# Destination of the elementwise result in the row-maximum sweeps (VectorE scores-plus-bias reduction)

A Trainium2 kernel in raw Bass, reviewed for correctness before it was run.

## The reference

~~~python
import numpy as np
import jax
import jax.numpy as jnp
def _softmax(x, axis=-1):
    return jax.nn.softmax(x, axis=axis)
def _gelu(x):
    return jax.nn.gelu(x, approximate=True)
def _silu(x):
    return jax.nn.silu(x)
def _sigmoid(x):
    return jax.nn.sigmoid(x)
def _layernorm(x, axis=-1, eps=1e-5):
    m = jnp.mean(x, axis=axis, keepdims=True)
    v = jnp.var(x, axis=axis, keepdims=True)
    return (x - m) / jnp.sqrt(v + eps)
def _scatter_add(tgt, idx, src, axis=0):
    return tgt.at[idx].add(src)
def _segment_sum(src, seg, n):
    return jax.ops.segment_sum(src, seg, n)
kernel_name = 'mk_adj_preln_d2_adj_128_7e5ce6'
def setup_inputs(seed: int = 0):
    np.random.seed(seed)
    _w = jnp.asarray
    def _rec_inputs():
        import jax
        import jax.numpy as jnp
        _gk = jax.random.key(seed)
        x = -0.000929 + 1 * jax.random.normal(jax.random.fold_in(_gk, 1), (3327, 128), jnp.float32)
        _w = (1.0 + jnp.arange(3327, dtype=jnp.float32)) ** -0.5
        _w = _w / _w.mean()
        _pij = jnp.clip(0.00120228 * _w[:, None] * _w[None, :], 0.0, 1.0)
        _a = jax.random.uniform(jax.random.fold_in(_gk, 2), (3327, 3327)) < _pij
        _a = jnp.logical_or(_a, jnp.eye(3327, dtype=bool))
        _af = _a.astype(jnp.float32)
        _af = _af * jax.random.uniform(jax.random.fold_in(_gk, 3), (3327, 3327), jnp.float32, 0.05, 1)
        adj = _af
        return x, adj
    x, adj = _rec_inputs()
    def _L0_gnn_setup():
        import jax, jax.numpy as jnp
        import numpy as np
        N = 8192
        F = 128
        key = jax.random.key(seed)
        k1, k2, k3 = jax.random.split(key, 3)
        x = jax.random.normal(k1, (N, F), dtype=jnp.float32)
        adj = jax.random.uniform(k2, (N, N), dtype=jnp.float32)
        limit = float(np.sqrt(6.0 / (F + F)))
        weight = jax.random.uniform(k3, (F, F), dtype=jnp.float32, minval=-limit, maxval=limit)
        return {'x': x, 'adj': adj, 'weight': weight}
    _L0_gnn_all = _L0_gnn_setup()
    _L0_gnn_in = {k: v for k, v in _L0_gnn_all.items() if k in ('weight', )}
    del _L0_gnn_all
    def _L1_gnn_setup():
        import jax, jax.numpy as jnp
        import numpy as np
        N = 1024
        D = 128
        H = 8
        key = jax.random.key(seed)
        ks = jax.random.split(key, 7)
        s = (D * H) ** (-0.5)
        return {'x': jax.random.normal(ks[0], (N, D), dtype=jnp.float32), 'spatial_encoding': jax.random.normal(ks[1], (N, N), dtype=jnp.float32), 'edge_encoding': jax.random.normal(ks[2], (N, N), dtype=jnp.float32), 'Wq': jax.random.normal(ks[3], (D * H, D), dtype=jnp.float32) * s, 'Wk': jax.random.normal(ks[4], (D * H, D), dtype=jnp.float32) * s, 'Wv': jax.random.normal(ks[5], (D * H, D), dtype=jnp.float32) * s, 'Wo': jax.random.normal(ks[6], (D, D * H), dtype=jnp.float32) * s}
    _L1_gnn_all = _L1_gnn_setup()
    _L1_gnn_in = {k: v for k, v in _L1_gnn_all.items() if k in ('Wq', 'Wk', 'Wv', 'Wo', )}
    del _L1_gnn_all
    return {
        "x": x,
        "adj": adj,
        "L0_gnn_weight": _L0_gnn_in["weight"],
        "L1_gnn_Wq": _L1_gnn_in["Wq"],
        "L1_gnn_Wk": _L1_gnn_in["Wk"],
        "L1_gnn_Wv": _L1_gnn_in["Wv"],
        "L1_gnn_Wo": _L1_gnn_in["Wo"],
    }
def reference(x, adj, L0_gnn_weight, L1_gnn_Wq, L1_gnn_Wk, L1_gnn_Wv, L1_gnn_Wo):
    import jax
    import jax.numpy as jnp
    def _L0_gnn_ref(x, adj, weight):
        import jax, jax.numpy as jnp
        import numpy as np
        N = 8192
        F = 128
        n = adj.shape[0]
        adj_hat = adj + jnp.eye(n, dtype=adj.dtype)
        deg = jnp.sum(adj_hat, axis=1)
        d_inv_sqrt = (deg + 1e-08) ** (-0.5)
        support = d_inv_sqrt[:, None] * adj_hat * d_inv_sqrt[None, :]
        out = jnp.matmul(jnp.matmul(support, x), weight)
        return jax.nn.relu(out)
    def _L1_gnn_ref(x, spatial_encoding, edge_encoding, Wq, Wk, Wv, Wo):
        import jax, jax.numpy as jnp
        import numpy as np
        N = 1024
        D = 128
        H = 8
        n, d = x.shape
        h = Wq.shape[0] // d
        scale = d ** (-0.5)
        q = (x @ Wq.T).reshape(d, n, h)
        k = (x @ Wk.T).reshape(d, n, h)
        v = (x @ Wv.T).reshape(d, n, h)
        a = jnp.einsum('dnh,dmh->dnm', q, k) * scale
        a = a + spatial_encoding + edge_encoding
        a = jax.nn.softmax(a, axis=2)
        out = jnp.einsum('dnm,dmh->dnh', a, v)
        out = out.reshape(n, h * d)
        return out @ Wo.T
    h = jnp.maximum(_layernorm(x, axis=-1), 0.0)
    x = x + _L0_gnn_ref(h, adj, L0_gnn_weight)
    h = jnp.maximum(_layernorm(x, axis=-1), 0.0)
    x = x + _L1_gnn_ref(h, adj, adj, L1_gnn_Wq, L1_gnn_Wk, L1_gnn_Wv, L1_gnn_Wo)
    return x
_drawn_inputs = setup_inputs
def setup_inputs(seed=0):
    import zlib
    import numpy as np
    out = dict(_drawn_inputs(seed))
    spreads = {}
    factors = {'L1_gnn_Wq': 8.0, 'L1_gnn_Wk': 8.0, 'L1_gnn_Wv': 6.345, 'L1_gnn_Wo': 8.0}
    for name, (base, spread) in spreads.items():
        noise = np.random.default_rng([zlib.crc32(name.encode()), seed]).standard_normal(out[name].shape)
        drawn = base * np.exp(spread * noise) if base else spread * noise
        out[name] = jnp.asarray(drawn.astype(out[name].dtype))
    for name, factor in factors.items():
        out[name] = (out[name] * factor).astype(out[name].dtype)
    return out
~~~

## The kernel before

This version passed the check below.

Parts that the change does not touch are left out, as marked.

~~~python
import concourse.bass as bass
from concourse import mybir
from contextlib import ExitStack
def graph_layers_kernel(nc, x, adj, w0, wq, wk, wv, wo, out):
    fp32 = mybir.dt.float32
    fp16 = mybir.dt.float16
    ACT = mybir.ActivationFunctionType
    ALU = mybir.AluOpType
    AX = mybir.AxisListType
    N, F = x.shape
    P = 128
    NT = (N + P - 1) // P
    NP = NT * P
    LAST = N - (NT - 1) * P
    H = wq.shape[0] // F
    HEADS = F
    GH = 8
    NG = HEADS // GH
    WB = 416
    HW = WB // 2
    NBL = NP // WB
    XC = 416
    XB = 64
    XG = 13
    LEAD = 184
    EU = 160
    XT = 7
    RB = 3
    ORDER = ("xy01v", "0xy1v", "0x1y", "x0y1v", "x01yv", "v0xy1v", "x01y", "0vxy1", "0xy1v", "0xy1V", "0xy1", "0xyV1")
    HELD = 14
    FIRST = 24
    LATER = (1, 0, 1)
    AK = 12
    QR = 8
    PIECES = ((0, 9), (9, 18), (18, 26))
    KR = 52
    XR = 40
    GP = NP * P
    HALF_SCALE = float(F) ** -0.5 / 2
    MAX_STEP = 64.0
    FAR = -1.0e30
    LOW = -3.0e38
    EPS = 1e-5
    def dram(name, shape, dt):
        return nc.dram_tensor(name, shape, dt)
    tail_t = dram("adj_tail", (NP, 2 * XC), fp32)
    last_t = dram("adj_last", (P, NP), fp32)
    adjT_t = dram("adj_by_key", (NP, NP), fp32)
    q_t = dram("q_planes", (4 * H, GP), fp16)
    k_t = dram("k_planes", (2 * H, GP), fp16)
    v_t = dram("v_rows", (NP, H * P), fp32)
    m_t = dram("maxima", (3, 4, GH, NP), fp16)
    oh_t = dram("out_planes", (H + 1, GP), fp32)
    adj_tail, adj_last, adjT, v_rows = tail_t.ap(), last_t.ap(), adjT_t.ap(), v_t.ap()
    x1_t = dram("x_after_0", (NP, F), fp32)
    x1_rows = x1_t.ap().rearrange("(t p) f -> p t f", p=P)
    adjT_cols = adjT.rearrange("(t p) n -> p t n", p=P)
    def by_head(t, rows):
        return bass.AP(t, 0, [[GP, rows], [N, HEADS], [1, NP]])
    q_heads, k_heads = by_head(q_t, 4 * H), by_head(k_t, 2 * H)
    k_pairs = k_heads.rearrange("r (a b) m -> r a b m", b=2)
    q_pairs = q_heads.rearrange("r (a b) m -> r a b m", b=2)
    m_pairs = m_t.ap().rearrange("g r (a b) m -> g r a b m", b=2)
    v_heads = bass.AP(v_t, 0, [[H, NP], [N * H, HEADS], [1, H]]).rearrange("(t p) d h -> p t d h", p=P)
    o_heads = bass.AP(oh_t, 0, [[GP, H + 1], [N, HEADS], [1, N]])
    def by_row(t, rows):
        return t.ap().rearrange("r (i b) -> i r b", b=P)
    q_rows, k_rows, oh_rows = by_row(q_t, 4 * H), by_row(k_t, 2 * H), by_row(oh_t, H + 1)
    ds = bass.ds
    def identity(pool, tile, n, ready, done):
        pool.memset(tile, 0.0).then_inc(ready, 1)
        wait(pool, ready, 1)
        pool.affine_select(out=tile, in_=tile, compare_op=ALU.not_equal, fill=1.0, base=0,
                           pattern=[[-1, n]], channel_multiplier=1).then_inc(done, 1)
    top = ExitStack()
    gate = {}
    def wait(eng, sem, value):
        eng.wait_ge(sem, value)
        if not isinstance(value, int):
            eng.sem_inc(gate[0], 1)
    with top:
        gate[0] = top.enter_context(nc.semaphore("s_gate"))
        def open_(ctx):
            return (lambda n, s, d: ctx.enter_context(nc.sbuf_tensor(n, s, d)),
                    lambda n, s, d: ctx.enter_context(nc.psum_tensor(n, s, d)),
                    lambda n: ctx.enter_context(nc.semaphore(n)))
        with ExitStack() as shared:
            sb, pb, sem = open_(shared)
            mq = [sb(f"mq{i}", [P, GH, 2 * P], fp16) for i in range(3)]
            mk = [sb(f"mk{i}", [P, GH, XC], fp16) for i in range(3)]
            adj_row = [sb(f"adj_row{i}", [P, 2 * XC], fp32) for i in range(4)]
            m_part = [sb(f"m_part{i}", [P, 4, 2 * GH], fp32) for i in range(2)]
            m_full = [sb(f"m_full{i}", [P, 2 * GH], fp32) for i in range(2)]
            m_neg = sb("m_neg", [P, 2 * GH], fp32)
            m_pln = [sb(f"m_pln{i}", [P, 2, 4, GH], fp16) for i in range(2)]
            m_tr = sb("m_tr", [P, 2, 32], fp16)
            X = [pb(f"X{i}", [P, 2, 512], fp32) for i in range(2)]
            s_mq = [sem(f"s_mq{i}") for i in range(3)]
            s_mk = [sem(f"s_mk{i}") for i in range(3)]
            s_ar = [sem(f"s_ar{i}") for i in range(4)]
            s_x = [sem(f"s_x{i}") for i in range(2)]
            s_t = sem("s_t")
            s_pc = sem("s_pc")
            s_mp = sem("s_mp")
            s_mr = sem("s_mr")
            s_tr = sem("s_tr")
            s_st = sem("s_st")
            s_mx = sem("s_mx")
            OFF = (0, 3, 6)
            SPAN = 3 * NBL * NT * 4
            END = NBL * NT * 4
            def max_bias(sp, x, gi):
                c, t = gi // 2, gi % 2
                rows, cols = slice(x * 256 + t * P, x * 256 + (t + 1) * P), slice(c * 2 * XC, (c + 1) * 2 * XC)
                src = adj_last[:, cols] if 2 * x + t == NT - 1 else adj[rows, cols] if c < 3 else adj_tail[rows, :]
                sp.dma_start(adj_row[gi % 4][:], src).then_inc(s_ar[gi % 4], 16)
            def max_queries(sp, g, x, buf):
                cols = slice(x * 256, (x + 1) * 256)
                for rg in range(2):
                    base = 64 * rg
                    sp.dma_start(mq[buf][base:base + 8, :, :], q_heads[0:8, ds(g * GH, GH), cols]).then_inc(s_mq[buf], 16)
                    sp.dma_start(mq[buf][base + 8:base + 24, :, :], q_heads[0:16, ds(g * GH, GH), cols]).then_inc(s_mq[buf], 16)
            def max_keys(sp, g, c, buf):
                for rg in range(2):
                    base = 64 * rg
                    cols = slice((2 * c + rg) * XC, (2 * c + rg + 1) * XC)
                    sp.dma_start(mk[buf][base:base + 16, :, :], k_heads[0:16, ds(g * GH, GH), cols]).then_inc(s_mk[buf], 16)
                    sp.dma_start(mk[buf][base + 16:base + 24, :, :], k_heads[0:8, ds(g * GH, GH), cols]).then_inc(s_mk[buf], 16)
            def store_maxima(sp, third, x):
                for a in range(4):
                    dst = bass.AP(m_t, third * 4 * GH * NP + x * 256 + a * 32, [[NP, 4 * GH], [P, 2], [1, 32]])
                    sp.dma_start(dst, m_tr[32 * a:32 * a + 32, :, :]).then_inc(s_st, 16)
            def max_loads(sp, k, u, end):
                if u % 8 == 2 and u >= 10 and u // 8 + 3 < end // 8:
                    r = u // 8 + 3
                    wait(sp, s_t, k * SPAN + (u - 2))
                    max_bias(sp, r // 8 % XG, r % 8)
                if u % 16 == 2 and u >= 18 and u // 16 + 2 < end // 16:
                    m = u // 16 + 2
                    wait(sp, s_t, k * SPAN + (u - 2))
                    max_keys(sp, k * 3 + m // (4 * XG), m % 4, m % 3)
                if u % 64 == 10:
                    x = u // 64 + 2
                    if x < end // 64:
                        if x > 2:
                            wait(sp, s_t, k * SPAN + (u - 10))
                        max_queries(sp, k * 3 + x // XG, x % XG, x % 3)
                    x = u // 64 - 1
                    if x >= 0 and x < end // 64:
                        wait(sp, s_tr, k * 39 + (x + 1))
                        if x % XG == 0:
                            wait(sp, s_mx, k * (64 * 24) + (64 * NBL * (x // XG - 2) + 64 * 24))
                        store_maxima(sp, x // XG % 3, x % XG)
            def max_planes(pool, xh, p):
                wait(pool, s_mr, xh + 1)
                nc.gpsimd.tensor_scalar(m_neg[:], m_full[p][:], -1.0 / MAX_STEP, None, ALU.mult).then_inc(s_pc, 1)
                nc.gpsimd.tensor_scalar(m_pln[p][:, :, 0, :], m_full[p][:].rearrange("p (t d) -> p t d", t=2), -1.0 / MAX_STEP, None, ALU.mult).then_inc(s_pc, 1)
                wait(pool, s_pc, xh * 3 + 2)
                nc.gpsimd.tensor_tensor(m_pln[p][:, :, 1, :], m_neg[:].rearrange("p (t d) -> p t d", t=2), m_pln[p][:, :, 0, :], ALU.subtract).then_inc(s_pc, 1)
                wait(pool, s_pc, xh * 3 + 3)
                nc.gpsimd.tensor_scalar(m_pln[p][:, :, 2:4, :], m_pln[p][:, :, 0:2, :], -1.0, None, ALU.mult).then_inc(s_mp, 1)
                wait(pool, s_mp, xh + 1)
            def max_reduce(dve, xh):
                dve.wait_ge(s_t, xh * 64 + 64)
                nc.vector.tensor_reduce(m_full[xh % 2][:], m_part[xh % 2][:].rearrange("p c a -> p a c"), AX.X, ALU.max).then_inc(s_mr, 1)
            def max_turn(dve, xh):
                dve.wait_ge(s_mp, xh + 1)
                dve.wait_ge(s_st, xh * 64 + 64)
                nc.vector.transpose(m_tr[:].rearrange("p a b -> p (a b)"), m_pln[xh % 2][:].rearrange("p t a d -> p (t a d)")).then_inc(s_tr, 1)
            def sweep(dve, v):
                xh, u = v // 64, v % 64
                gi, d = u // 8, u % 8
                c, t = gi // 2, gi % 2
                if d == 0:
                    dve.wait_ge(s_ar[gi % 4], xh * 32 + 16 * (gi // 4 + 1))
                dve.wait_ge(s_x[u % 2], xh * 32 + (u // 2 + 1))
                x_ = X[u % 2][:, :, 0:XC]
                nc.vector.tensor_tensor_reduce(out=x_, in0=x_, in1=adj_row[gi % 4][:].rearrange("p (a b) -> p a b", a=2),
                                               scale=1.0, scalar=LOW, op0=ALU.add, op1=ALU.max,
                                               accum_out=m_part[xh % 2][:, c, GH * t + d:GH * t + d + 1]).then_inc(s_t, 1)
                if u == 1 and xh:
                    max_reduce(dve, xh - 1)
                if u == 6 and xh:
                    max_turn(dve, xh - 1)
            def maximum(pe, k, u, rg, end):
                if u >= end:
                    return
                c, t, d = u // 16, u // 8 % 2, u % 8
                x = u // 64
                if rg == 1:
                    if u % 64 == 0:
                        pe.wait_ge(s_mq[x % 3], k * (64 * 13) + 64 * (x // 3 + 1))
                    if u % 16 == 0:
                        pe.wait_ge(s_mk[c % 3], k * (64 * 52) + 64 * (c // 3 + 1))
                    if u >= 2:
                        pe.wait_ge(s_t, k * SPAN + (u - 1))
                base = 64 * rg
                done = nc.tensor.matmul(X[u % 2][:, rg, 0:XC], mq[x % 3][base:base + XR, d, t * P:(t + 1) * P], mk[c % 3][base:base + XR, d, :], start=True, stop=True)
                if rg == 0:
                    done.then_inc(s_x[u % 2], 1)
            with ExitStack() as c1:
                sb, pb, sem = open_(c1)
                row = [sb(f"row{i}", [P, NP], fp32) for i in range(RB)]
                aT = [sb(f"aT{i}", [P, NT, P], fp32) for i in range(2)]
                xs = sb("xs", [P, NT, F], fp32)
                hn = sb("hn", [P, NT, F], fp32)
                wT = sb("wT", [F, 3, H * P], fp32)
                ident = sb("ident", [P, P], fp32)
                ones = sb("ones", [P, P], fp32)
                w0s = sb("w0s", [F, F], fp32)
                q_parts = [sb(f"q_parts{i}", [P, 4, H * P], fp16) for i in range(2)]
                k_parts = [sb(f"k_parts{i}", [P, 2, H * P], fp16) for i in range(2)]
                v_out = [sb(f"v_out{i}", [P, H * P], fp32) for i in range(2)]
                aggs = [sb(f"aggs{i}", [F, P], fp32) for i in range(2)]
                upd_s = sb("upd_s", [P, F], fp32)
                h2 = sb("h2", [P, F], fp32)
                hT = [sb(f"hT{i}", [F, P], fp32) for i in range(2)]
                stats = sb("stats", [P, NT, 6], fp32)
                mv = sb("mv", [P, NT, 2], fp32)
                rstd = sb("rstd", [P, NT], fp32)
                expo = sb("expo", [P, NT], fp32)
                deg = sb("deg", [P, NT], fp32)
                dis = sb("dis", [P, NT], fp32)
                minus = sb("minus", [P, 2], fp16)
                w_sum = sb("w_sum", [P, 2], fp32)
                power = sb("power", [P, 4], fp32)
                base = sb("base", [P, 4], fp32)
                scales = sb("scales", [P, 2], fp32)
                wst = aT[1][:, 0:3 * H, :].rearrange("p (i h) f -> p i h f", h=H)
                w_sq = v_out[0]
                tr = [pb(f"tr{i}", [P, 512], fp32) for i in range(2)]
                pj = pb("pj", [P, 512], fp32)
                acc = pb("acc", [P, 512], fp32)
                agg, upd, hTp, wsum = acc[:, 0:P], pj[:, 0:P], pj[:, P:2 * P], pj[:, 2 * P:2 * P + 2]
                s_zero = sem("s_zero")
                s_id = sem("s_id")
                s_rp = sem("s_rp")
                s_pad = sem("s_pad")
                s_cst = sem("s_cst")
                s_in = sem("s_in")
                s_w = sem("s_w")
                s_ld = [sem(f"s_ld{i}") for i in range(RB)]
                s_ll = sem("s_ll")
                s_tl = [sem(f"s_tl{i}") for i in range(RB)]
                s_tz = sem("s_tz")
                s_deg = sem("s_deg")
                s_lnv = sem("s_lnv")
                s_rstd = sem("s_rstd")
                s_d = sem("s_d")
                s_c = sem("s_c")
                s_h = sem("s_h")
                s_ws = sem("s_ws")
                s_wm = sem("s_wm")
                s_wb = sem("s_wb")
                s_wp = sem("s_wp")
                s_wt = sem("s_wt")
                s_wc = sem("s_wc")
                s_trp = [sem(f"s_trp{i}") for i in range(2)]
                s_ev = [sem(f"s_ev{i}") for i in range(2)]
                s_ag = sem("s_ag")
                s_agc = sem("s_agc")
                s_u = sem("s_u")
                s_res = sem("s_res")
                s_var = sem("s_var")
                s_rs2 = sem("s_rs2")
                s_h2 = sem("s_h2")
                s_ht = sem("s_ht")
                s_htc = sem("s_htc")
                s_pj = sem("s_pj")
                s_hi = sem("s_hi")
                s_ng = sem("s_ng")
                s_lo = sem("s_lo")
                s_nl = sem("s_nl")
                s_vc = sem("s_vc")
                s_at = [sem(f"s_at{i}") for i in range(2)]
                s_oq = [sem(f"s_oq{i}") for i in range(2)]
                s_ok = [sem(f"s_ok{i}") for i in range(2)]
                s_ov = [sem(f"s_ov{i}") for i in range(2)]
                s_xo = sem("s_xo")
                GROUPS = [(4 * i, min(4, NT - 4 * i)) for i in range((NT + 3) // 4)]
                GN = len(GROUPS)
                def slot(t):
                    return (NT - 1 - t) % RB
                def loads_until(t, second):
                    if t == NT - 1:
                        return s_ll, 64 if second else 32
                    n = sum(1 for a in range(t, NT - 1) if slot(a) == slot(t))
                    if second and t >= RB:
                        n = sum(1 for a in range(NT - 1) if slot(a) == slot(t)) + sum(1 for a in range(RB, t + 1) if slot(a) == slot(t))
                    return s_ld[slot(t)], 16 * n
                def units_at(t, g):
                    if t < XT or t >= XT + EU // 8:
                        return []
                    u = 8 * (t - XT) + g + (g > 3)
                    return [u, u + 1] if g == 3 else [u]
                with nc.Block() as block:
                    @block.sync
                    def _(sp):
                        def load(t, second):
                            s, r0 = slot(t), t * P
                            if t == NT - 1:
                                sp.dma_start(row[s][0:112, 0:N], adj[r0:r0 + 112, :]).then_inc(s_ll, 16)
                                sp.dma_start(row[s][112:LAST, 0:N], adj[r0 + 112:N, :]).then_inc(s_ll, 16)
                            else:
                                sp.dma_start(row[s][:, 0:N], adj[r0:r0 + P, :]).then_inc(s_ld[s], 16)
                        sp.sem_inc(s_st, 64)
                        sp.sem_inc(s_mx, 64 * 24)
                        sp.dma_start(xs[:, 0:NT - 1, :], x[0:(NT - 1) * P, :].rearrange("(t p) f -> p t f", p=P)).then_inc(s_in, 16)
                        wait(sp, s_pad, RB + 1)
                        sp.dma_start(xs[0:LAST, NT - 1, :], x[(NT - 1) * P:N, :]).then_inc(s_in, 16)
                        for i in range(NT):
                            t = NT - 1 - i
                            if i >= RB:
                                wait(sp, s_tz, 16)
                                wait(sp, s_deg, i - RB + 1)
                                wait(sp, s_tl[i % RB], 16 * (i // RB))
                            load(t, False)
                            if i == RB - 1:
                                sp.dma_start(w0s[:], w0[:, :]).then_inc(s_in, 16)
                                for j, rows in enumerate((wq.rearrange("(b h) f -> b h f", h=H), wk.rearrange("(b h) f -> b h f", h=H),
                                                          wv.rearrange("(j p) f -> p j f", p=P))):
                                    sp.dma_start(wst[:, j, :, :], rows).then_inc(s_w, 16)
                        for s in range(RB):
                            wait(sp, s_tl[s], 16 * len(range(s, NT, RB)))
                        for t in range(NT + 2):
                            if 1 <= t and t - 1 + RB < NT:
                                n = GN * t - 1
                                wait(sp, s_trp[n % 2], n // 2 + 1)
                                wait(sp, s_trp[1 - n % 2], (n - 1) // 2 + 1)
                                load(t - 1 + RB, True)
                            if 1 <= t <= NT:
                                n = GN * t - 1
                                wait(sp, s_ev[n % 2], n // 2 + 1)
                                wait(sp, s_ev[1 - n % 2], (n - 1) // 2 + 1)
                                sp.dma_start(adjT_cols[:, :, (t - 1) * P:t * P], aT[(t - 1) % 2][:]).then_inc(s_at[(t - 1) % 2], 16)
                            if t >= 2:
                                e = t - 2
                                s, r = e % 2, slice(e * P, (e + 1) * P)
                                wait(sp, s_ng, 2 * e + 2)
                                wait(sp, s_lo, 4 * e + 4)
                                wait(sp, s_nl, 2 * e + 2)
                                sp.dma_start(q_rows[r, :, :], q_parts[s][:].rearrange("p s (h b) -> p (s h) b", b=P)).then_inc(s_oq[s], 16)
                                sp.dma_start(k_rows[r, :, :], k_parts[s][:].rearrange("p s (h b) -> p (s h) b", b=P)).then_inc(s_ok[s], 16)
                                wait(sp, s_vc, 2 * e + 2)
                                sp.dma_start(v_rows[r, :], v_out[s][:]).then_inc(s_ov[s], 16)
                            if t == 2:
                                wait(sp, s_cst, 12)
                                sp.dma_start(oh_t.ap()[:, N * P:GP], ones[0:H + 1, :]).then_inc(s_xo, 16)
                            if t == NT:
                                wait(sp, s_res, 2 * NT - 2)
                                sp.dma_start(x1_rows[:, 0:NT - 1, :], xs[:, 0:NT - 1, :]).then_inc(s_xo, 16)
                            if t == NT + 1:
                                wait(sp, s_res, 2 * NT)
                                sp.dma_start(x1_rows[:, NT - 1:NT, :], xs[:, NT - 1:NT, :]).then_inc(s_xo, 16)
                            if t == XT - 1:
                                for s in range(2):
                                    wait(sp, s_oq[s], 16)
                                    wait(sp, s_ok[s], 16)
                                for b in range(2):
                                    max_queries(sp, 0, b, b)
                                    max_keys(sp, 0, b, b)
                                    max_bias(sp, 0, 2 * b)
                                    max_bias(sp, 0, 2 * b + 1)
                                max_keys(sp, 0, 2, 2)
                            for g in range(GN):
                                for u in units_at(t, g):
                                    max_loads(sp, 0, u, END * NG)
                        wait(sp, s_xo, 48)
                        for s in range(2):
                            wait(sp, s_at[s], 16 * (NT // 2))
                            wait(sp, s_oq[s], 16 * (NT // 2))
                            wait(sp, s_ok[s], 16 * (NT // 2))
                            wait(sp, s_ov[s], 16 * (NT // 2))
                    @block.gpsimd
                    def _(pool):
                        pool.memset(row[slot(NT - 1)][96:P, :], 0.0).then_inc(s_rp, 1)
                        wait(pool, s_rp, 1)
                        for s in range(RB):
# ... lines 379 to 417 left out
                    def _(act):
                        for i in range(NT):
# ... lines 420 to 430 left out
                            if t == NT - 1:
                                act.dma_start(adj_last[:, :], row[s][:]).then_inc(s_tz, 16)
                            act.dma_start(adj_tail[t * P:(t + 1) * P, :], row[s][:, 6 * XC:8 * XC]).then_inc(s_tl[s], 16)
                        def project(t, i, h):
                            e, s, cols = t - 1, (t - 1) % 2, slice(512 * h, 512 * h + 512)
# ... lines 436 to 639 left out
            with ExitStack() as c4:
# ... lines 641 to 647 left out
                O = pb("O", [P, 512], fp32)
                S = [pb(f"S{i}", [P, 512], fp32) for i in range(3)]
# ... lines 650 to 679 left out
                BORN = {(0, 0): 0, (2, 1): 7, (1, 0): 2, (0, 1): 3, (2, 0): 4, (1, 1): 5}
                BACK = {0: (0, 0, 0), 1: (2, 1, -1), 2: (1, 0, 0), 3: (0, 1, 0), 4: (2, 0, 0), 5: (1, 1, 0)}
# ... lines 682 to 695 left out
                AFTER = HELD + 2
                LATE = FIRST + 4
# ... lines 698 to 954 left out
        with ExitStack() as c5:
# ... lines 956 to 980 left out
            CUTS = (0, 8, 16, 22, 25)
# ... lines 982 to 1053 left out
_INS = ['x', 'adj', 'L0_gnn_weight', 'L1_gnn_Wq', 'L1_gnn_Wk', 'L1_gnn_Wv', 'L1_gnn_Wo']
def kernel(**inputs):
# ... lines 1056 to 1061 left out
    for name in _INS:
        a = _np.ascontiguousarray(inputs[name])
        arrays[f"in_{name}"] = a
        args.append(nc.dram_tensor(f"in_{name}", a.shape, _mybir.dt.from_np(a.dtype), kind="ExternalInput").ap())
    n, f = inputs["x"].shape
    args.append(nc.dram_tensor("out_0", (n, f), _mybir.dt.float32, kind="ExternalOutput").ap())
# ... lines 1068 to 1071 left out
~~~

## The change

Each sweep adds the adjacency bias to a two-bank block of scores and reduces it to one maximum per row. Only `accum_out` is used afterwards, so the elementwise sum need not return to PSUM. The change sends that sum to an SBUF scratch tile, `swept`, so that VectorE only reads the PSUM banks. The reduction, the bias ring and the handshake with TensorE stay as they were.

~~~diff
--- before.py
+++ after.py
@@ -93,8 +93,9 @@
             m_full = [sb(f"m_full{i}", [P, 2 * GH], fp32) for i in range(2)]
             m_neg = sb("m_neg", [P, 2 * GH], fp32)
             m_pln = [sb(f"m_pln{i}", [P, 2, 4, GH], fp16) for i in range(2)]
             m_tr = sb("m_tr", [P, 2, 32], fp16)
+            swept = sb("swept", [P, 2, XC], fp32)
             X = [pb(f"X{i}", [P, 2, 512], fp32) for i in range(2)]
             s_mq = [sem(f"s_mq{i}") for i in range(3)]
             s_mk = [sem(f"s_mk{i}") for i in range(3)]
             s_ar = [sem(f"s_ar{i}") for i in range(4)]
@@ -174,9 +175,9 @@
                 if d == 0:
                     dve.wait_ge(s_ar[gi % 4], xh * 32 + 16 * (gi // 4 + 1))
                 dve.wait_ge(s_x[u % 2], xh * 32 + (u // 2 + 1))
                 x_ = X[u % 2][:, :, 0:XC]
-                nc.vector.tensor_tensor_reduce(out=x_, in0=x_, in1=adj_row[gi % 4][:].rearrange("p (a b) -> p a b", a=2),
+                nc.vector.tensor_tensor_reduce(out=swept[:], in0=x_, in1=adj_row[gi % 4][:].rearrange("p (a b) -> p a b", a=2),
                                                scale=1.0, scalar=LOW, op0=ALU.add, op1=ALU.max,
                                                accum_out=m_part[xh % 2][:, c, GH * t + d:GH * t + d + 1]).then_inc(s_t, 1)
                 if u == 1 and xh:
                     max_reduce(dve, xh - 1)
~~~

## The check

The check is the build for the chip, then a run in the instruction-level simulator with its race detector on. The run must end, and the outputs must be finite and agree with the reference within bounds. The ways it can end:

A. it passes
B. a data race: two accesses to the same memory (SBUF, PSUM or DRAM) that nothing orders, a PSUM bank conflict among them
C. a semaphore race: a wait that different increments can meet, or an increment or clear that is not ordered with a wait and can change what the wait sees
D. deadlock or hang: instructions wait on each other for ever, whether the build finds the cycle, the simulator stops, or the run times out
E. NaN or inf turns up in an output or on the way
F. wrong values: finite, but they differ from the reference by more than the check allows
G. a read of memory that was never written or still holds another tile's data, or an access out of bounds
H. the build refuses the kernel: no space, an operand or instruction that the hardware rules do not allow, or a check of the builder such as low-precision accumulation
I. the chip stops the program with an error

## The review, before the run

**`swept`: writers and readers.** This is the place that deserves the least trust. The tile is a single `[P, 2, XC]` buffer that every call of `sweep` writes in full, and nothing reads it. There are 64 sweeps per `xh`, and each one covers the same 3328 bytes per partition.

Before the change, sweep u wrote `X[u % 2]`. Sweeps u-1 and u therefore used different banks. Sweeps u-2 and u were separated by `pe.wait_ge(s_t, k * SPAN + (u - 1))`, then the matmul, then `s_x`. The new tile has no such alternation.

What orders sweep 1 after sweep 0:
- Sweep 1 waits on `s_x[1] >= 1`. That comes from the unit 1 matmuls, which have no `s_t` wait because `u >= 2` is false.
- `s_ar` is waited on only at `d == 0`, and it counts DMA loads.
- VectorE does not wait on `s_t` between the two.

For a general unit u, the matmul waits for `s_t >= u - 1`, so sweeps 0..u-2 have finished. Sweep u-1 is never included, so the chain is exactly one short.

`max_reduce` waits on `s_t` at `xh * 64 + 64`, but it runs after sweep 1 of the next `xh` and covers only the previous 64. The SP waits in `max_loads` trail by two or ten units. `units_at` also returns `[u, u + 1]` at `g == 3`, so two sweeps can be close together.

What remains is VectorE program order. The Trainium skill's page "VectorE: DVE Perf Modes" says the drain between VectorE instructions is not a data-visibility fence, and that a same-engine read-after-write was measured stale without a semaphore. The hazard here is write-after-write on a value nobody reads, so the numbers would be right. A race detector that asks for a semaphore edge would still report it.

The kernel itself suggests such edges are needed. Pool's memset of `row[slot(NT - 1)][96:P, :]` increments `s_rp`, and Pool waits on `s_rp` before entering the loop over the row buffers. That looks like a wait placed between overlapping writes on one engine, though the loop body is not shown. `max_reduce` likewise waits on VectorE's own `s_t`. Two buffers selected by `u % 2` would have inherited the existing chain.

**`X` banks.** TensorE writes and VectorE now only reads. `s_x` fires on the `rg == 0` matmul, which follows `rg == 1` in TensorE order. Reuse still waits for `s_t`, which is incremented by the sweep that read the bank. No shown code reads the biased values back from `X`. Safe.

**`m_part`.** The column `GH * t + d` within `c` is unchanged, with one column per unit. Reuse after two `xh` is ordered through `s_mr`, `s_mp` and `max_turn`. Safe.

**Semaphore counts.** There is still one `s_t` increment per sweep and no new wait. `SPAN` and every threshold stay valid, so no new deadlock or semaphore race appears.

**Operands.** `in0` is in PSUM, while `in1`, `out` and `accum_out` are in SBUF. There is only one PSUM tensor input, as before. Shapes are `[P, 2, 416]` throughout and everything is fp32. Safe.

**Values.** The sum and the maximum are computed from the same inputs. `swept` is never read, so it cannot supply NaN or stale data.

**Space.**
- The shared tiles were about 46.7 KB per partition; with `swept` they are about 50.0 KB.
- The `c1` tiles come to about 144.2 KB: rows 39.9, `aT` 26.6, `xs` and `hn` 26.6, `wT` 12.3, the q/k/v buffers 32.8, and the rest small.
- That totals about 194 KB, under the roughly 208 KiB usable.
- The allocations of `c4` are mostly hidden, so a small risk of overflow remains there.

The main doubt is whether the detector accepts program order for two writes by one in-order engine. The kernel's own waits suggest that it does not.

Chances: A 0.31, B 0.57, C 0.01, D 0.01, E 0.01, F 0.01, G 0.01, H 0.06, I 0.01.

Forecast: B.

## The result

The version failed with a data race.

~~~text
RaceCondition: Single-core race (core 0)
WRITE(swept) without proper synchronization with prior op WRITE(swept) which is DVE instruction #183, but this WRITE is only synchronized with DVE instructions through #181.
Prior Instruction I-2027 : DVE TENSOR_TENSOR_REDUCE_ADD_MAX wait:S[s_x0]>=1 out=[dt.float32@swept_set:[[832, 128], [1, 832]], dt.float32@m_part0_set:[[64, 128], [1, 1]]] in=[dt.float32@X0_set:[[1024, 128], [512, 2], [1, 416]], dt.float32@adj_row0_set:[[832, 128], [1, 832]], -300000000000000000000000000000000000000, 1] isa_opcode=174 verify=True op_name=TENSOR_TENSOR_REDUCE_ADD_MAX rd1_en=True subdim=0 shape=CustomDveShape.TTSS imm2=0.0 row=1 perf_max=0 stateful=False 
Current Instruction I-2029 : DVE TENSOR_TENSOR_REDUCE_ADD_MAX wait:S[s_x1]>=1 out=[dt.float32@swept_set:[[832, 128], [1, 832]], dt.float32@m_part0_set+1:[[64, 128], [1, 1]]] in=[dt.float32@X1_set:[[1024, 128], [512, 2], [1, 416]], dt.float32@adj_row0_set:[[832, 128], [1, 832]], -300000000000000000000000000000000000000, 1] isa_opcode=174 verify=True op_name=TENSOR_TENSOR_REDUCE_ADD_MAX rd1_en=True subdim=0 shape=CustomDveShape.TTSS imm2=0.0 row=1 perf_max=0 stateful=False 
~~~

## The repair

A later version passed the same check. Against the failing version:

~~~diff
--- before.py
+++ after.py
@@ -88,19 +88,19 @@
             sb, pb, sem = open_(shared)
             mq = [sb(f"mq{i}", [P, GH, 2 * P], fp16) for i in range(3)]
             mk = [sb(f"mk{i}", [P, GH, XC], fp16) for i in range(3)]
             adj_row = [sb(f"adj_row{i}", [P, 2 * XC], fp32) for i in range(4)]
             m_part = [sb(f"m_part{i}", [P, 4, 2 * GH], fp32) for i in range(2)]
             m_full = [sb(f"m_full{i}", [P, 2 * GH], fp32) for i in range(2)]
             m_neg = sb("m_neg", [P, 2 * GH], fp32)
             m_pln = [sb(f"m_pln{i}", [P, 2, 4, GH], fp16) for i in range(2)]
             m_tr = sb("m_tr", [P, 2, 32], fp16)
-            swept = sb("swept", [P, 2, XC], fp32)
+            swept = [sb(f"swept{i}", [P, 2, XC], fp32) for i in range(2)]
             X = [pb(f"X{i}", [P, 2, 512], fp32) for i in range(2)]
             s_mq = [sem(f"s_mq{i}") for i in range(3)]
             s_mk = [sem(f"s_mk{i}") for i in range(3)]
             s_ar = [sem(f"s_ar{i}") for i in range(4)]
             s_x = [sem(f"s_x{i}") for i in range(2)]
             s_t = sem("s_t")
             s_pc = sem("s_pc")
             s_mp = sem("s_mp")
             s_mr = sem("s_mr")
@@ -170,19 +170,19 @@
                 nc.vector.transpose(m_tr[:].rearrange("p a b -> p (a b)"), m_pln[xh % 2][:].rearrange("p t a d -> p (t a d)")).then_inc(s_tr, 1)
             def sweep(dve, v):
                 xh, u = v // 64, v % 64
                 gi, d = u // 8, u % 8
                 c, t = gi // 2, gi % 2
                 if d == 0:
                     dve.wait_ge(s_ar[gi % 4], xh * 32 + 16 * (gi // 4 + 1))
                 dve.wait_ge(s_x[u % 2], xh * 32 + (u // 2 + 1))
                 x_ = X[u % 2][:, :, 0:XC]
-                nc.vector.tensor_tensor_reduce(out=swept[:], in0=x_, in1=adj_row[gi % 4][:].rearrange("p (a b) -> p a b", a=2),
+                nc.vector.tensor_tensor_reduce(out=swept[u % 2][:], in0=x_, in1=adj_row[gi % 4][:].rearrange("p (a b) -> p a b", a=2),
                                                scale=1.0, scalar=LOW, op0=ALU.add, op1=ALU.max,
                                                accum_out=m_part[xh % 2][:, c, GH * t + d:GH * t + d + 1]).then_inc(s_t, 1)
                 if u == 1 and xh:
                     max_reduce(dve, xh - 1)
                 if u == 6 and xh:
                     max_turn(dve, xh - 1)
             def maximum(pe, k, u, rg, end):
                 if u >= end:
                     return
~~~

## Which parts matter

Each of these was run through the same check:

- only the part of the repair at lines 179 to 179 (from `nc.vector.tensor_tensor_reduce(out=swept[:], in0=x_, in1=adj_row[gi % `) of the failing version: was refused by the build ("AssertionError: custom_op TENSOR_TENSOR_REDUCE_ADD_MAX: partition size mismatch: AP[0] has 2 partitions, AP[1] has 128 partitions /   line 1069, in kernel: graph_layers_kernel(nc, *args) /   line 470, in graph_layers_kernel: @block.vector")

## Why

**The fault.** The change gives the elementwise result a single home, `swept = sb("swept", [P, 2, XC], fp32)`, and every sweep writes all of it with `out=swept[:]`. In `sweep` and `maximum`, no semaphore wait puts one sweep's write after the write of the sweep just before it.

**Which two sweeps the tool names.** The prior instruction waits `S[s_x0]>=1` and writes its accumulator to the first column of `m_part0`. The current one waits `S[s_x1]>=1` and writes `m_part0_set+1`. In `sweep`, the threshold is `xh * 32 + (u // 2 + 1)`. The value 1 on `s_x[0]` means `xh = 0`, `u = 0`, and on `s_x[1]` it means `xh = 0`, `u = 1`. These are the first two sweeps.

**Why nothing orders them.**
- Sweep 1 has `d = 1`, so it does not wait on `s_ar`. Its only wait is on `s_x[1]`.
- `s_x[1]` is raised by the unit 1 matmul with `rg == 0`.
- In `maximum`, the wait `pe.wait_ge(s_t, k * SPAN + (u - 1))` stands under `if u >= 2`, so unit 1 reaches TensorE without waiting for any sweep.

The wait that sweep 1 does make therefore carries no news of sweep 0. The tool counts it this way: the prior write is DVE instruction #183, and the current write is synchronized only through #181. Program order on VectorE is not accepted as an edge. What instruction #181 is cannot be told from the code shown.

**The same gap at later units.** For `u >= 2` the matmul waits for `s_t` to reach `u - 1`, which covers sweeps 0 to u-2. Sweep u-1 is left out. The chain was built for two alternating buffers. The earlier version wrote `X[u % 2]`, where that distance is exactly enough, and it passed.

**What the repair does.** It allocates two tiles, `swept0` and `swept1`, and writes `out=swept[u % 2][:]`. Now sweep 2 is the next to write `swept0`:
- Sweep 2 waits for `s_x[0] >= 2`.
- That increment comes from the unit 2 matmul with `rg == 0`, which, as the waits are placed, follows the `rg == 1` matmul on TensorE (the calls are not shown).
- The `rg == 1` matmul waits for `s_t >= 1`, which sweep 0 raises.

The path is sweep 0, `s_t`, TensorE, `s_x[0]`, sweep 2. The parity holds from one `xh` to the next because each has 64 units, an even number. Within one `k`, this supplies a real semaphore path between successive writes of one tile; it does not hide the pair from the checker. Which units TensorE issues at the start of a new `k`, and so whether they have an `s_t` wait, lies in lines not shown. The repaired version passed.

**Which lines matter.** Both changed lines belong to the repair. The write line alone was refused by the build, "AP[0] has 2 partitions, AP[1] has 128 partitions", since `swept[u % 2]` then indexes the partition dimension of one tensor. That run shows that the index needs the list; it says nothing more about the race. The allocation line alone is not run.

Another cure would keep one tile and make each sweep wait on `s_t` for the sweep before it, at the price of that wait on every sweep (not run).

## On a chip

Harm to the results is unlikely: `swept` is a new name that no line in the diff reads, and the maximum leaves through `accum_out` into separate columns, so the order in which two dead writes land does not matter. This rests on the code. The Trainium skill's page "VectorE: DVE Perf Modes" does say that the drain between VectorE instructions is not a data-visibility fence, but its measurements concern reads after writes, and no chip run is shown.

## The review in hindsight

The review was right, and the deciding step was the count behind "the chain is exactly one short". It took the waits of sweep 1 one at a time, found that `if u >= 2` lets unit 1 through without an `s_t` wait, and so named the very pair that the tool reported. It also saw why the old destination had been safe, and that two tiles selected by `u % 2` would inherit the chain, which is what the repair does.

One support was weaker than it was made to sound. "`max_reduce` likewise waits on VectorE's own `s_t`" concerns a read of `m_part` after a write, so it sets no precedent for two writes that nobody reads. The `s_rp` example is the closer one, and the review said that the loop body behind it was not visible. The 0.31 left on a pass reflects that open question about the checker; the run closes it.

## What to carry to other kernels

When an instruction's unwanted output moves from a rotating buffer to a scratch tile, count the distance of the existing semaphore chain again. A chain that waits for step u-2 reaches far enough back for two buffers used in turn, and not for one. In this check, two full writes of one tile by VectorE need a semaphore path or an explicit drain between them, even when nothing reads the tile. Giving the scratch the same rotation index as the buffer it replaces can reuse the ordering already there; check that the chain covers every access of the scratch, any reader and the first steps of each loop included.
